# A change to a kernel

A Trainium2 kernel in raw Bass for eight cores. Each change is traced through the code before it is run; then its result is given, and at the end why.

## The inputs

The reference program's inputs, by name, type and shape, before any split over the cores:

~~~text
L0_attn_hidden_states: float32 [8, 2048, 1024]
L0_attn_Wq: float32 [256, 1024]
L0_attn_Wk: float32 [256, 1024]
L0_attn_Wv: float32 [1024, 1024]
L0_attn_Wo: float32 [1024, 1024]
L0_attn_g_weight: float32 [64]
L0_ffn_W1: float32 [4096, 1024]
L0_ffn_b1: float32 [4096]
L0_ffn_W2: float32 [1024, 4096]
L0_ffn_b2: float32 [1024]
~~~

## The kernel

This version passes the check below. Parts that the changes do not touch are left out, as marked.

~~~python
import contextlib
import math
import numpy as np
import concourse.bass as bass
import concourse.mybir as mybir
from concourse.bass_utils import run_bass_kernel_spmd
F32 = mybir.dt.float32
BF16 = mybir.dt.bfloat16
AF = mybir.ActivationFunctionType
ALU = mybir.AluOpType
AX = mybir.AxisListType.X
T = 2048
D = 1024
E = 64
FF = 4096
NT = 16
KD = 8
NI = 32
NJ = 32
SC = 1.0 / math.sqrt(32.0)
BI = 4.0 / math.sqrt(32.0)
KB = 1024
SBUF_BASE = 16512
EMPTIED_BY = {"q": "D", "k": "D", "qk": "D", "qg": "A", "qv": "AD", "s": "A",
              "vk": "AD", "v": "A", "kx": "A", "q2": "A", "vv": "A", "v1": "A", "t": "A",
              "wo": "D", "th": "D"}
TH_SLOT = 26
def ln_tile(i):
    return {0: 5, 1: 6, 2: 8, 3: 9}.get(i, i + 7 if i <= 8 else None)
LN_LATE = {0: 4, 2: 7, 4: 10}
def turned_first(i):
    t = ln_tile(i - 1) if i else None
    return () if t is None else (t,)
def turned_late(i):
    return (LN_LATE[i],) if i in LN_LATE else ()
def own_unit(n):
    if 16 <= n < 28:
        return ("kx", n)
    return ("v", n) if n % 16 == 15 else ("vk", n)
def side_unit(i):
    B, ph = i // 4, i % 4
    if i < 16:
        base = 16 + 4 * (B - 1)
        if B == 0:
            return (None, None, ("qk", 1), ("qg", 1))[ph]
        return (("vv", base), ("qk", B + 1), ("qv", B + 1), ("v1", base + 3))[ph]
    elif B < 7 and ph in (1, 2):
        return (("qk", "qg")[ph - 1], B + 1)
    return None
def side_value(B):
    return 16 + 4 * (B - 2) + 2
def value_unit(n):
    if not 16 <= n < 28:
        return own_unit(n)
    m, r = divmod(n - 16, 4)
    return (("vv", n), ("vv", n - 1), ("qv", m + 2), ("v1", n))[r]
def square_unit(B):
    return ("qv" if 2 <= B <= 4 else "qg", B)
N_FIRST = 17
N_SETUP = 26
# ... lines 61 to 79 left out
UNITS = unit_table()
UID = {u: n for n, u in enumerate(UNITS)}
A_DONE = []
D_DONE = []
# ... lines 84 to 86 left out
PAIR_NO = [(n - UID[("s", 31)]) % 2 for n in range(len(UNITS))]
# ... lines 88 to 91 left out
LAST_ON_PAIR = [max([m for m in range(n) if PAIR_NO[m] == PAIR_NO[n]], default=None)
                for n in range(len(UNITS))]
LOADS = [("a1", n) for n in range(16)] + [("t1", n) for n in range(12)]
# ... lines 95 to 97 left out
LID = {x: n for n, x in enumerate(LOADS)}
STG = [n % 2 for n in range(28)] + [None] * (len(LOADS) - 28)
# ... lines 100 to 103 left out
ORD = [STG[:n + 1].count(STG[n]) for n in range(len(LOADS))]
GP_Q = {3: 1, 6: 2, 10: 3, 14: 4, 18: 5, 22: 6, 26: 7}
GP_LOADS = {8: [0, 1], 25: [16], 26: [17], 30: [18]}
# ... lines 107 to 110 left out
T_PE = 4
# ... lines 112 to 114 left out
def updates(i):
    return i + 1 if i < 15 else i
NU = 16
NG = 2 * NU
PRODUCTS = ("P1", "P7", "P5", "P6", "P2", "P4", "P3")
def up_order():
    order = []
    for g in range(NG):
        for name in PRODUCTS:
            if name not in ("P7", "P4"):
                order.append((g, name))
            elif g >= 2:
                order.append((g - 1, name))
        if g == 0:
            order += [(0, "P7"), (0, "P4")]
    return order + [(NG - 1, "P7"), (NG - 1, "P4")]
UP_NO = {x: n + 1 for n, x in enumerate(up_order())}
DOWN_NO = {}
for _q in (0, 1):
    for _b in ("C11", "C12", "C21", "C22"):
        DOWN_NO[(_q, _b)] = len(DOWN_NO) + 1
for _q in range(2, 8):
    for _b in ("P1", "P5", "P6", "P2", "P7", "P3", "P4"):
        DOWN_NO[(_q, _b)] = len(DOWN_NO) + 1
OUT = []
for _q in range(8):
    _a, _b = 8 * (_q // 4) + _q % 4, 8 * (_q // 4) + 4 + _q % 4
    if _q < 2:
        OUT += [("C11", _a, 0), ("C12", _a, 1), ("C21", _b, 0), ("C22", _b, 1)]
    else:
        OUT += [("C11", _a, 0), ("C22", _b, 1), ("C12", _a, 1), ("C21", _b, 0)]
def out_no(q, name):
    return 4 * q + [x[0] for x in OUT[4 * q:4 * q + 4]].index(name)
LAST_OF = {"C11": "P2", "C22": "P7", "C12": "P3", "C21": "P4"}
ROW_SUM_AT = {21: "T1", 23: "T2", 25: "T4", 27: "T3"}
SIGN_AT = {20: 0, 22: 1, 24: 2, 26: 3, 28: 4, 30: 5}
def build_program():
    nc = bass.Bass("TRN2", target_bir_lowering=False)
    x_d = nc.dram_tensor("x", [T, D], F32, kind="ExternalInput").ap()
    wqk_d = nc.dram_tensor("wqk", [2, 128, KD, 256], F32, kind="ExternalInput").ap()
    wv_d = nc.dram_tensor("wv", [2, KD, 128, 512], F32, kind="ExternalInput").ap()
    wo_d = nc.dram_tensor("wo", [KD, 2, 128, 512], F32, kind="ExternalInput").ap()
    g_d = nc.dram_tensor("g128", [128, 1], F32, kind="ExternalInput").ap()
    w1_d = nc.dram_tensor("w1r", [16, 4, 128, 512], F32, kind="ExternalInput").ap()
    b1_d = nc.dram_tensor("b1r", [128, 32], F32, kind="ExternalInput").ap()
    w2_d = nc.dram_tensor("w2r", [16, 4, 128, 512], F32, kind="ExternalInput").ap()
    b2_d = nc.dram_tensor("b2r", [1, D], F32, kind="ExternalInput").ap()
    out_d = nc.dram_tensor("out", [T, D], F32, kind="ExternalOutput").ap()
    res_scr = nc.dram_tensor("res_scr", [T, D], F32, kind="Internal").ap()
    h_scr = nc.dram_tensor("h_scr", [NJ, 128, 4, 256], BF16, kind="Internal").ap()
    def at(name, shape, dt, off_kb):
        return nc.alloc_sbuf_tensor_at(name, shape, dt,
                                       offset=SBUF_BASE + int(off_kb * KB))
# ... lines 168 to 173 left out
    tx = {("T1", 0): at("tx10", [128, 4, 4, 128], BF16, 60),
          ("T2", 0): at("tx20", [128, 4, 4, 128], BF16, 76),
          ("T4", 0): at("tx40", [128, 4, 4, 128], BF16, 200),
          ("T1", 1): at("tx11", [128, 4, 4, 128], BF16, 84),
          ("T2", 1): at("tx21", [128, 4, 4, 128], BF16, 88),
          ("T4", 1): at("tx41", [128, 4, 4, 128], BF16, 48)}
    hP = [at("hP0", [128, 4, 16, 2, 128], BF16, 148),
          at("hP1", [128, 4, 16, 2, 128], BF16, 116)]
    hst = at("hst", [128, 2, 1024], BF16, 80)
    s5 = at("s5", [128, 2, 512], F32, 180)
    u2 = at("u2", [128, 2, 512], F32, 184)
# ... lines 185 to 195 left out
    res = at("res", [128, 4, 512], F32, 36)
# ... lines 197 to 223 left out
    KX = at("KX", [128, 8, 64], BF16, 196.5)
# ... lines 225 to 231 left out
    C_G, C_EPS, C_BI, C_Z, C_O, C_J = 0, 1, 2, 3, 4, 12
# ... lines 233 to 235 left out
    C_ST = 80
    C_MV = 104
    C_SD = 108
    C_RC = 110
    C_SS = 112
    C_SR = 128
    C_RI = 144
    C_ONES = 256
    def cc(col, n=1):
        return consts[:, col:col + n]
    nc.const_aps.register(F32, 0.0, cc(C_Z))
    nc.const_aps.register(F32, 1.0, cc(C_O))
    pSS = nc.alloc_psum_tensor("pSS", [128, 1024], F32)
    pST = nc.alloc_psum_tensor("pST", [128, 1024], F32)
    pY = nc.alloc_psum_tensor("pY", [128, 1024], F32)
    pW = nc.alloc_psum_tensor("pW", [128, 1024], F32)
    def set_of(g):
        return (pSS, pST) if g == 0 or g % 2 else (pW, pY)
    def set_before(g):
        return {0: None, 1: 0, 2: None}.get(g, g - 2)
    def up_bank(g, name):
        v, w = set_of(g)
        return {"C11": v[:, 0:512], "C12": v[:, 512:1024],
                "C21": w[:, 0:512], "C22": w[:, 512:1024]}[name]
    def down_bank(q, name):
        v, w = (pSS, pST) if q % 2 else (pW, pY)
        return {"C11": v[:, 0:512], "C12": v[:, 512:1024],
                "C21": w[:, 0:512], "C22": w[:, 512:1024]}[name]
    def h_part(q, u, par, half):
        return hP[u // 8][:, q % 4, 2 * (u % 8) + par, half, :]
    def h_parts(q, jh, par, half):
        return hP[jh][:, q % 4, par:16:2, half, :]
    def bank(key, half=0):
        t = (pSS, pW, pY)[PAIR_NO[UID[key]]]
        return t[:, 512 * half:512 * half + 512]
    def banks(key):
        return (pSS, pW, pY)[PAIR_NO[UID[key]]][:]
    ctx = contextlib.ExitStack()
    def S(name):
        return ctx.enter_context(nc.semaphore(name))
    class Ring:
        def __init__(self, name, k):
            self.s = [S(f"{name}{n}") for n in range(k)]
        def inc(self, dma, i):
            dma.then_inc(self.s[i % len(self.s)], 16)
        def wait_done(self, e, i):
            e.wait_ge(self.s[i % len(self.s)], 16 * (i // len(self.s) + 1))
    dC = S("dC"); dB2 = S("dB2"); dX = Ring("dX", 4); dA2 = Ring("dA2", 3)
    dQK = [S("dQK0"), S("dQK1")]; dV0 = [S("dV0a"), S("dV0b")]; dV1 = [S("dV1a"), S("dV1b")]; dWO = S("dWO")
    dQS = S("dQS"); dQP = S("dQP"); dQR = S("dQR"); dYT = Ring("dYT", 2); dXS = Ring("dXS", 2)
    dRS = Ring("dRS", 3); dRL = Ring("dRL", 4); dO = Ring("dO", 4)
    dL = [S(f"dL{n}") for n in range(6)]
    sIO = S("sIO"); gMK = S("gMK"); sMS = S("sMS"); sSU = S("sSU")
    sLB = S("sLB"); sLA = S("sLA"); sLS = S("sLS"); sLR = S("sLR"); sXN = S("sXN")
    pWU = S("pWU"); pYD = S("pYD"); pU = S("pU")
    pTH = S("pTH"); pT = S("pT"); pP = S("pP"); pD = S("pD")
    aT = S("aT"); aW = S("aW"); aYS = S("aYS"); aRS = S("aRS"); aS0 = S("aS0")
    sA1 = S("sA1"); sA1D = S("sA1D"); sA2 = [S("sA2a"), S("sA2d")]; sSG = S("sSG"); sRW = S("sRW"); aG = S("aG")
    aSD = S("aSD"); aS5 = S("aS5"); aU2 = S("aU2")
    aDS = S("aDS"); aD5 = S("aD5"); aDU = S("aDU")
    dQM = S("dQM"); dW = S("dW"); dKF = S("dKF"); dRD = S("dRD"); dRC = S("dRC")
    dNM = S("dNM"); dS1 = S("dS1"); sTR = S("sTR"); sTH = S("sTH"); sTC = S("sTC")
    sWOG = S("sWOG"); sT1 = S("sT1"); sT2 = S("sT2"); sTA = S("sTA")
    dRB = S("dRB"); dRX = S("dRX"); dOE = S("dOE"); dRU = S("dRU")
    dC12 = S("dC12"); dC22 = S("dC22"); sTS = S("sTS")
    sWA = S("sWA"); sWS = S("sWS"); sTW = S("sTW"); sTWA = S("sTWA"); sHA = S("sHA")
    sH = {"S1": S("sH1"), "S2": S("sH2"), "S3": S("sH3"), "S4": S("sH4")}
    dHS = [S("dHS0"), S("dHS1")]; dHL = Ring("dHL", 2)
    def load_done(e, key):
        n = LID[key]
        e.wait_ge(dL[STG[n]], 16 * ORD[n])
    def unit_filled(e, key):
        e.wait_ge(pWU, UID[key] + 1)
    def unit_emptied(e, key):
        if "A" in EMPTIED_BY[key[0]]:
            e.wait_ge(aW, A_DONE[UID[key]])
        if "D" in EMPTIED_BY[key[0]]:
            e.wait_ge(dW, D_DONE[UID[key]])
    def bank_free(e, key):
        m = LAST_ON_PAIR[UID[key]]
        if m is not None:
            unit_emptied(e, UNITS[m])
    def q_ready(e, B):
        unit_emptied(e, ("qk" if B else "q", B))
    def k_ready(e, B):
        unit_emptied(e, ("qk" if B else "k", B))
    TURN = (pW, pSS, pST, pY)
    def product(e, g, name):
        e.wait_ge(pP, UP_NO[(g, name)])
    def down_product(e, q, name):
        e.wait_ge(pD, DOWN_NO[(q, name)])
    def evicted(e, q, name):
        e.wait_ge(dOE, out_no(q, name) + 1)
    def turned(e, t):
        if t < T_PE:
            e.wait_ge(aT, t + 1)
        else:
            unit_emptied(e, ("t", t))
    Q_SHARE = 4
    def values(n):
        return v2[:, n - 16, :] if 16 <= n < 28 else vk[:, n % 2, 0:512]
    def q_block(e, B, heads, done):
        q_ready(e, B)
        for h in heads:
            e.dma_start(out=qblk[16 * h:16 * h + 16, B % 2, h, :],
                        in_=qkT[16 * h:16 * h + 16, B % 2, 0, :]).then_inc(done, 16)
    def sync_stream(e):
        def x_in(t):
            dX.inc(e.dma_start(out=xr[:, t % 4, :],
                               in_=x_d[t * 128:(t + 1) * 128, :]), t)
        def x_next(t):
            e.wait_ge(sXN, t + 1)
            if t == 0:
                e.wait_ge(dQK[0], 16)
            elif t <= 2:
                e.wait_ge(dV0[t - 1], 16)
            if t + 4 < NT:
                x_in(t + 4)
# ... lines 354 to 357 left out
        def q_raw(B):
            q_ready(e, B)
            for g in range(2):
                e.dma_start(out=qf1[64:128, B % 2, g, :],
                            in_=qkT[64 * g:64 * g + 64, B % 2, 0, :]).then_inc(dQR, 16)
        def y_out(i):
            e.wait_ge(dNM, i + 1)
            if i >= 2:
                dYT.wait_done(e, i - 2)
            dYT.inc(e.dma_start(
                out=yT[:, i % 16, 4 * (i // 16):4 * (i // 16) + 4, :],
                in_=ytm[:, i % 2, :].rearrange("p (b i) -> p b i", b=4, i=128),
                transpose=True), i)
        def res_out(c):
            unit_emptied(e, ("wo", 16 + c))
            dRS.inc(e.dma_start(out=res_scr[c * 128:(c + 1) * 128, :],
                                in_=rst[:, c % 3, :]), c)
        for t in range(3):
# ... lines 376 to 393 left out
        for c in (13, 14, 15):
            res_out(c)
        def a2_in(n):
            if n >= 3:
                e.wait_ge(sA2[(n - 3) % 2], (n - 3) // 2 + 1)
            else:
                unit_filled(e, ("wo", 31))
            dA2.inc(e.dma_start(
                out=stg2[n % 3][:].rearrange("p (m f) -> p m f", m=4, f=512),
                in_=w2_d[n].rearrange("m p f -> p m f")), n)
        def spill(u):
            for par in range(2):
                e.wait_ge(aG, 2 * (2 * u + 1) + 1 + par)
                e.dma_start(out=h_scr[2 * u + par].rearrange("p k x -> p (k x)"),
                            in_=hst[:, par, :]).then_inc(dHS[par], 16)
        for n in range(3):
            a2_in(n)
        for f in range(2, NG + 1):
            if 3 <= f < 16:
                a2_in(f)
            if f % 2 == 0:
                spill((f - 2) // 2)
        def res_in(n):
            name, t, dh = OUT[n]
            if n >= 4:
                dO.wait_done(e, n - 4)
            dRL.inc(e.dma_start(out=res[:, n % 4, :],
                                in_=res_scr[t * 128:(t + 1) * 128,
                                            dh * 512:(dh + 1) * 512]), n)
            if n >= 2:
                e.wait_ge(dRX, n - 1)
            dXS.inc(e.dma_start(out=xs[:, n % 2, :],
                                in_=x_d[t * 128:(t + 1) * 128,
                                        dh * 512:(dh + 1) * 512]), n)
        def final_out(n):
            name, t, dh = OUT[n]
            e.wait_ge(dOE, n + 1)
            dO.inc(e.dma_start(out=out_d[t * 128:(t + 1) * 128,
                                         dh * 512:(dh + 1) * 512],
                               in_=res[:, n % 4, :]), n)
        def h_in(q):
            for jh in range(2):
                dHL.inc(e.dma_start(
                    out=hP[jh][:, q % 4, :, :, :].rearrange("p j h t -> p j (h t)"),
                    in_=h_scr[16 * jh:16 * jh + 16, :, q % 4, :].rearrange(
                        "j p x -> p j x")), 2 * (q - 4) + jh)
        e.wait_ge(sT2, 16)
        for c in (13, 14, 15):
            dRS.wait_done(e, c)
        for par in range(2):
            e.wait_ge(dHS[par], 16 * NU)
        for n in range(3):
            res_in(n)
        for n in range(32):
            if n in (0, 4, 12, 16):
                q = {0: 0, 4: 1, 12: 2, 16: 3}[n]
                down_product(e, q, "C22" if q < 2 else "P4")
                h_in(q + 4)
            final_out(n)
            if n + 3 < 32:
                res_in(n + 3)
        for n in range(28, 32):
            dO.wait_done(e, n)
    def gp_stream(e):
        e.iota(tio[:].rearrange("p a b -> p (a b)"), [[1, 128]], base=0,
               channel_multiplier=-1,
               allow_small_or_imprecise_dtypes=True).then_inc(sIO, 1)
# ... lines 461 to 480 left out
        def wo_in(n):
            e.dma_start(
                out=wo[:, 2 * n:2 * n + 2, :].rearrange("p k (h f) -> p (k h) f",
                                                        h=2, f=512),
                in_=wo_d[2 * n:2 * n + 2].rearrange("k h p f -> p (k h) f")
            ).then_inc(dWO, 16)
        def load(n):
            kind, u = LOADS[n]
            before = [m for m in range(n) if STG[m] == STG[n]]
            if before:
                was, wu = LOADS[before[-1]]
                if was == "a1" and wu in A1_DVE:
                    e.wait_ge(sA1D, A1_DVE.index(wu) + 1)
                elif was == "a1":
                    e.wait_ge(sA1, A1_ACT.index(wu) + 1)
                else:
                    e.wait_ge({"t1": sT1, "t2": sT2}[was], wu + 1)
            if kind == "t2" and u < 2:
                e.wait_ge(sA2[1], 7 + u)
            if kind == "t2" and u in (8, 9):
                product(e, NG - 1, "P4")
            src = w1_d[u] if kind in ("a1", "t1") else w2_d[u]
            e.dma_start(out=stg[STG[n]][:].rearrange("p (m f) -> p m f", m=4, f=512),
                        in_=src.rearrange("m p f -> p m f")).then_inc(dL[STG[n]], 16)
# ... lines 505 to 519 left out
            if i == 10:
                e.dma_start(out=b2bc[:], in_=b2_d.broadcast_to([128, D])).then_inc(dB2, 16)
            for n in GP_LOADS.get(i, []):
                load(n)
        for n in range(19, len(LOADS)):
            load(n)
    def vec_stream(e):
        su = [0]
        def pub(ins):
            su[0] += 1
            ins.then_inc(sSU, 1)
        def fence():
            e.wait_ge(sSU, su[0])
        def ln_a(t):
            dX.wait_done(e, t)
            s6 = C_ST + 12 * (t % 2)
            e.bn_stats(cc(s6, 6), xr[:, t % 4, 0:512]).then_inc(sLB, 1)
            e.bn_stats(cc(s6 + 6, 6), xr[:, t % 4, 512:1024]).then_inc(sLB, 1)
            e.wait_ge(sLB, 2 * t + 2)
            e.bn_aggr(cc(C_MV + 2 * (t % 2), 2), cc(s6, 12)).then_inc(sLA, 1)
        def ln_b(t):
            e.wait_ge(sLS, t + 1)
            e.reciprocal(cc(C_RC + t % 2), cc(C_SD + t % 2)).then_inc(sLR, 1)
            if t >= T_PE + 2:
                unit_filled(e, ("t", t - 2))
            elif t >= 2:
                e.wait_ge(pT, t - 1)
            e.wait_ge(sLR, t + 1)
            e.tensor_scalar(xn_tm[:, t % 2, :], xr[:, t % 4, :],
                            cc(C_MV + 2 * (t % 2)), cc(C_RC + t % 2),
                            ALU.subtract, ALU.mult).then_inc(sXN, 1)
# ... lines 551 to 610 left out
        def empty_first(kind, half):
            unit_filled(e, (kind, 0))
            e.tensor_copy(qkT[:, 0, half, :], bank((kind, 0))).then_inc(dW, 1)
        def empty_qk(B):
            unit_filled(e, ("qk", B))
            e.tensor_copy(qkT[:, B % 2, :, :].rearrange("p a t -> p (a t)"),
                          banks(("qk", B))).then_inc(dW, 1)
        def empty_kx(n):
            key = own_unit(n)
            if key[0] == "vk":
                unit_filled(e, key)
                e.tensor_copy(vk[:, n % 2, 512:1024], bank(key, 1)).then_inc(dW, 1)
        def empty_v(B):
            unit_filled(e, ("qv", B))
            e.tensor_copy(values(side_value(B)), bank(("qv", B), 1)).then_inc(dW, 1)
# ... lines 626 to 657 left out
        def rms_and_scale(i):
            b = i % 2
            e.wait_ge(aRS, i + 1)
            ri = cc(C_RI + 8 * b, 8)
            e.reciprocal(ri, cc(C_SR + 8 * b, 8)).then_inc(dRC, 1)
            if i >= 2:
                dYT.wait_done(e, i - 2)
            e.wait_ge(dRC, i + 1)
            e.tensor_tensor(
                ytm[:, b, :].rearrange("p (h f) -> p h f", h=8, f=E),
                pY[:, 512 * b:512 * b + 512].rearrange("p (h f) -> p h f", h=8, f=E),
                ri.unsqueeze(2).broadcast_to([128, 8, E]), ALU.mult).then_inc(dNM, 1)
        def square_sums(i):
            b = i % 2
            e.wait_ge(aYS, i + 1)
            e.tensor_reduce(cc(C_SS + 8 * b, 8),
                            ysq[:].rearrange("p (h f) -> p h f", h=8, f=E),
                            AX, ALU.add).then_inc(dRD, 1)
        def empty_wo(i):
            c = i - 16
            unit_filled(e, ("wo", i))
            if c >= 3:
                dRS.wait_done(e, c - 3)
            if c == 0:
                e.wait_ge(dB2, 16)
            e.tensor_tensor(rst[:, c % 3, :], banks(("wo", i)), b2bc[:],
                            ALU.add).then_inc(dW, 1)
        def abs_sum(key, col):
            load_done(e, key)
            e.tensor_reduce(cc(col), stg[STG[LID[key]]][:], AX, ALU.add,
                            apply_absolute_value=True).then_inc(sA1D, 1)
        def sum_part(i):
            if i in A1_SLOT and A1_SLOT.index(i) in A1_DVE:
                n = A1_SLOT.index(i)
                abs_sum(("a1", n), C_A1 + n)
        def abs_sum2(n):
            dA2.wait_done(e, n)
            e.tensor_reduce(cc(C_A2 + n), stg2[n % 3][:], AX, ALU.add,
                            apply_absolute_value=True).then_inc(sA2[1], 1)
        def threshold(src, n, col):
            e.tensor_scalar(cc(C_TH), src, 1.0 / (FF * D), 1e-8, ALU.mult,
                            ALU.max).then_inc(sTH, 1)
            e.wait_ge(sTH, n + 1)
            e.tensor_scalar(cc(col), cc(C_TH), 0.5, None, ALU.mult).then_inc(sTC, 1)
            e.tensor_scalar(cc(col + 1), cc(C_TH), -0.5, None,
                            ALU.mult).then_inc(sTC, 1)
            e.wait_ge(sTC, 2 * n + 2)
        tern = [0]
        def ternary(dst, key, col, done, part=slice(0, 2048)):
            load_done(e, key)
            src = stg[STG[LID[key]]][:, part]
            dst = dst[:, part]
            e.tensor_single_scalar(dst, src, cc(col + 1), ALU.is_lt).then_inc(sTA, 1)
            tern[0] += 1
            e.wait_ge(sTA, tern[0])
            last = e.scalar_tensor_tensor(dst, src, cc(col), dst, ALU.is_gt,
                                          ALU.subtract)
            if part.stop == 2048:
                last.then_inc(done, 1)
        def ternary1(u, part=slice(0, 2048)):
            if u == 1:
                unit_filled(e, own_unit(31))
            if u == 2:
                for c in (13, 14, 15):
                    dRS.wait_done(e, c)
            if u >= 3:
                product(e, 2 * (u - 3) + 1, "P4")
            ternary(w1c[u % 3][:, 0:4, :].rearrange("p m f -> p (m f)"),
                    ("t1", u), C_T1, sT1, part)
        def sums1(u):
            w = w1c[u % 3]
            e.wait_ge(sT1, u + 1)
            e.tensor_tensor(w[:, 4, :], w[:, 2, :], w[:, 3, :], ALU.add).then_inc(sWA, 1)
            e.wait_ge(sWA, 2 * u + 1)
            e.tensor_tensor(w[:, 5, :], w[:, 4, :], w[:, 0, :],
                            ALU.subtract).then_inc(sWA, 1)
            e.tensor_tensor(w[:, 2, :], w[:, 0, :], w[:, 2, :], ALU.subtract)
            e.wait_ge(sWA, 2 * u + 2)
            e.tensor_tensor(w[:, 6, :], w[:, 1, :], w[:, 5, :],
                            ALU.subtract).then_inc(sWS, 1)
        def ternary2(u):
            load_done(e, ("t2", u))
            e.wait_ge(sSG, u + 1)
            dst = wr[u][:].rearrange("p j f -> p (j f)")
            e.scalar_tensor_tensor(dst, stg[STG[LID[("t2", u)]]][:], cc(C_T2), dst,
                                   ALU.is_gt, ALU.min).then_inc(sT2, 1)
# ... lines 744 to 762 left out
        def add12(g):
            product(e, g, "P3")
            e.wait_ge(aU2, g + 1)
            b = up_bank(g, "C12")
            e.tensor_tensor(b, b, u2[:, g % 2, :], ALU.add).then_inc(dC12, 1)
        def add22(g):
            product(e, g, "P7")
            e.wait_ge(aS5, g + 1)
            m = set_before(g)
            if m is not None:
                e.wait_ge(aG, 2 * m + 2)
            e.tensor_tensor(up_bank(g, "C22"), up_bank(g, "C21"), s5[:, g % 2, :],
                            ALU.add).then_inc(dC22, 1)
# ... lines 776 to 783 left out
        for i in range(NI):
            B = i // 4
# ... lines 786 to 855 left out
        for g in range(2, NG):
# ... lines 857 to 872 left out
            if g == 19:
                e.wait_ge(pTH, 1)
                threshold(up_bank(19, "C22")[:, 0:1], 1, C_T2)
            if g in SIGN_AT:
                ternary2(SIGN_AT[g])
        add22(NG - 1)
        add12(NG - 1)
        def sums2(u, name):
            t1, t2, t4 = (tw[k][:, u, :] for k in ("T1", "T2", "T4"))
            w = wr[u]
            if name == "T1":
                e.wait_ge(sT2, u + 1)
                e.tensor_tensor(t1, w[:, 1, :], w[:, 0, :], ALU.subtract).then_inc(sTWA, 1)
            elif name == "T2":
                e.wait_ge(sTWA, u + 1)
                e.tensor_tensor(t2, w[:, 3, :], t1, ALU.subtract).then_inc(sTW, 1)
            elif name == "T3":
                e.tensor_tensor(w[:, 1, :], w[:, 3, :], w[:, 1, :],
                                ALU.subtract).then_inc(sTW, 1)
            else:
                e.tensor_tensor(t4, w[:, 2, :], t2, ALU.subtract).then_inc(sTW, 1)
        hs = [0]
        def own_sum(ins):
            hs[0] += 1
            ins.then_inc(sHA, 1)
        def sums_h(q, name):
            if q >= 4:
                for jh in range(2):
                    dHL.wait_done(e, 2 * (q - 4) + jh)
            if q > 2:
                down_product(e, q - 1, {"S1": "P5", "S2": "P6", "S4": "P3",
                                        "S3": "P6"}[name])
            e.wait_ge(sHA, hs[0])
            for jh in range(2):
                a11, a12 = (h_parts(q, jh, par, 0) for par in range(2))
                a21, a22 = (h_parts(q, jh, par, 1) for par in range(2))
                s1, s2, s4 = (hS[k][:, 8 * jh:8 * jh + 8, :] for k in ("S1", "S2", "S4"))
                if name == "S1":
                    ins = e.tensor_tensor(s1, a21, a22, ALU.add)
                elif name == "S2":
                    ins = e.tensor_tensor(s2, s1, a11, ALU.subtract)
                elif name == "S3":
                    ins = e.tensor_tensor(a21, a11, a21, ALU.subtract)
                else:
                    ins = e.tensor_tensor(s4, a12, s2, ALU.subtract)
                own_sum(ins)
            e.wait_ge(sHA, hs[0])
            e.sem_inc(sH[name], 1)
        done = 0
        for u in range(len(SIGN_AT), NU):
            ternary2(u)
            while done * 10 < 16 * (u - 5):
                sums2(done, "T1")
                sums2(done, "T2")
                done += 1
        for name in ("S1", "S2", "S3", "S4"):
            sums_h(2, name)
        def out_part(n):
            q = n // 4
            name, t, dh = OUT[n]
            r = res[:, n % 4, :]
            dRL.wait_done(e, n)
            dXS.wait_done(e, n)
            e.tensor_tensor(r, r, xs[:, n % 2, :], ALU.add).then_inc(dRX, 1)
            e.wait_ge(dRX, n + 1)
            if q >= 2 and name == "C22":
                e.wait_ge(aD5, q - 1)
                e.tensor_tensor(r, r, ds5[:], ALU.add).then_inc(dRU, 1)
                e.wait_ge(dRU, 2 * (q - 2) + 1)
            if q >= 2 and name == "C12":
                e.wait_ge(aDU, q - 1)
                e.tensor_tensor(r, r, du2[:], ALU.add).then_inc(dRU, 1)
                e.wait_ge(dRU, 2 * (q - 2) + 2)
            down_product(e, q, name if q < 2 else LAST_OF[name])
            src = "C21" if q >= 2 and name == "C22" else name
            e.tensor_tensor(r, down_bank(q, src), r, ALU.add).then_inc(dOE, 1)
        for n in range(8):
            out_part(n)
        for u in range(NU):
            sums2(u, "T3")
        for u in range(NU):
            sums2(u, "T4")
        for q in range(2, 8):
            more = q + 1 < 8
            if more:
                sums_h(q + 1, "S1")
                sums_h(q + 1, "S2")
                sums_h(q + 1, "S3")
            out_part(4 * q)
            out_part(4 * q + 1)
            out_part(4 * q + 2)
            if more:
                sums_h(q + 1, "S4")
            out_part(4 * q + 3)
    def sca_stream(e):
        e.wait_ge(sSU, 4)
        e.activation(cc(C_J), cc(C_Z), AF.Sqrt)
        def ln_sqrt(t):
            e.wait_ge(sLA, t + 1)
            e.activation(cc(C_SD + t % 2), cc(C_MV + 2 * (t % 2) + 1), AF.Sqrt,
                         bias=cc(C_EPS)).then_inc(sLS, 1)
        def empty_own(n):
            key = own_unit(n)
            unit_filled(e, key)
            if key[0] in ("vk", "v"):
                ins = e.copy(vk[:, n % 2, 0:512], bank(key))
            else:
                ins = e.copy(vk[:, n % 2, 512:1024], bank(key))
            ins.then_inc(aW, 1)
        def empty_turned(t):
            unit_filled(e, ("t", t))
            e.copy(xnT[:, t, :, :].rearrange("p k f -> p (k f)"),
                   banks(("t", t))).then_inc(aW, 1)
        def features_q(n):
            unit_filled(e, ("q2", n))
            e.activation(qf0[:, n % 2, :, :].rearrange("p h f -> p (h f)"),
                         banks(("q2", n)), AF.Square).then_inc(aW, 1)
# ... lines 990 to 1002 left out
        def rms_sqrt(i):
            e.wait_ge(dRD, i + 1)
            e.activation(cc(C_SR + 8 * (i % 2), 8), cc(C_SS + 8 * (i % 2), 8), AF.Sqrt,
                         scale=1.0 / E, bias=cc(C_EPS)).then_inc(aRS, 1)
        def abs_sum(key, col, done):
            load_done(e, key)
            buf = stg[STG[LID[key]]][:]
            e.activation(buf, buf, AF.Abs, accum_out=cc(col)).then_inc(done, 1)
        def sum_part(i):
            if i in A1_SLOT and A1_SLOT.index(i) in A1_ACT:
                n = A1_SLOT.index(i)
                abs_sum(("a1", n), C_A1 + n, sA1)
        def turn_out(t):
            e.wait_ge(pT, t + 1)
            e.copy(xnT[:, t, :, :].rearrange("p k f -> p (k f)"),
                   TURN[t][:]).then_inc(aT, 1)
# ... lines 1019 to 1061 left out
        def seed(g):
            product(e, g, "P1")
            if g == 2:
                unit_emptied(e, ("wo", 30))
            elif g:
                e.wait_ge(aG, 2 * set_before(g) + 2)
            e.copy(up_bank(g, "C21"), up_bank(g, "C11")).then_inc(aSD, 1)
        def keep5(g):
            product(e, g, "P5")
            if g >= 2:
                e.wait_ge(dC22, g - 1)
            e.copy(s5[:, g % 2, :], up_bank(g, "C12")).then_inc(aS5, 1)
        def keep_u2(g):
            product(e, g, "P6")
            if g >= 2:
                e.wait_ge(dC12, g - 1)
            e.copy(u2[:, g % 2, :], up_bank(g, "C21")).then_inc(aU2, 1)
        def gelu(g, par):
            u, p = g // 2, g % 2
            j = 2 * u + par
            if par:
                product(e, g, "P4")
                e.wait_ge(dC22, g + 1)
            else:
                e.wait_ge(dC12, g + 1)
            if p and u:
                e.wait_ge(dHS[par], 16 * u)
            if p:
                dst = hst[:, par, :].rearrange("p (k h t) -> p h k t", k=4, h=2, t=128)
            else:
                dst = hP[j // 16][:, :, j % 16, :, :].rearrange("p k h t -> p h k t")
            e.activation(dst, set_of(g)[par][:].rearrange("p (h k t) -> p h k t",
                                                          h=2, k=4, t=128),
                         AF.Gelu, bias=cc(C_B1 + j)).then_inc(aG, 1)
        def abs_sum2(n):
            dA2.wait_done(e, n)
            buf = stg2[n % 3][:]
            e.activation(buf, buf, AF.Abs, accum_out=cc(C_A2 + n)).then_inc(sA2[0], 1)
        def sign2(u):
            load_done(e, ("t2", u))
            if u == 0:
                e.wait_ge(sTC, 4)
                e.wait_ge(sA2[0], 8)
                e.wait_ge(sA2[1], 8)
            if u == 3:
                for c in (13, 14, 15):
                    dRS.wait_done(e, c)
            if u in (4, 5):
                e.wait_ge(sT2, 4)
            elif u in (6, 7):
                e.wait_ge(sT2, 3)
            elif u >= 8:
                product(e, NG - 1, "P4")
            if u == 15:
                for par in range(2):
                    e.wait_ge(dHS[par], 16 * NU)
            e.activation(wr[u][:].rearrange("p j f -> p (j f)"),
                         stg[STG[LID[("t2", u)]]][:], AF.Sign,
                         bias=cc(C_T2)).then_inc(sSG, 1)
        seed(0)
        keep5(0)
        rms_sqrt(31)
        e.wait_ge(dC, 32)
        keep_u2(0)
        gelu(0, 0)
        gelu(0, 1)
        seed(1)
        keep5(1)
        keep_u2(1)
        for g in range(2, NG):
            seed(g)
            if g % 2 and 3 <= g <= 17:
                abs_sum2(g - 3)
            if g in SIGN_AT:
                sign2(SIGN_AT[g])
            keep5(g)
            gelu(g - 1, 0)
            keep_u2(g)
            gelu(g - 1, 1)
        gelu(NG - 1, 0)
        gelu(NG - 1, 1)
        for u in range(len(SIGN_AT), NU):
            sign2(u)
        for q in range(2, 8):
            down_product(e, q, "P1")
            evicted(e, q - 2, "C21")
            e.copy(down_bank(q, "C21"), down_bank(q, "C11")).then_inc(aDS, 1)
            down_product(e, q, "P5")
            if q > 2:
                evicted(e, q - 1, "C22")
            else:
                e.wait_ge(dC22, NG)
            e.copy(ds5[:], down_bank(q, "C12")).then_inc(aD5, 1)
            down_product(e, q, "P6")
            if q > 2:
                evicted(e, q - 1, "C12")
            else:
                e.wait_ge(dC22, NG)
            e.copy(du2[:], down_bank(q, "C21")).then_inc(aDU, 1)
    def ten_stream(e):
        def proj_q_or_k(dst, B, o):
            hf, t0 = B // 4, 4 * (B % 4)
            for kd in range(KD):
                mm = e.matmul(dst, wqk[:, hf, kd, o:o + 128],
                              xnT[:, t0:t0 + 4, kd, :],
                              start=(kd == 0), stop=(kd == KD - 1))
            return mm
        def proj_v(dst, n):
            hf, c = n // 16, n % 16
            for sem in (dV0, dV1)[hf]:
                e.wait_ge(sem, 16)
            turned(e, c)
            for kd in range(KD):
                mm = e.matmul(dst, xnT[:, c, kd, :], wv[:, hf, kd, :],
                              start=(kd == 0), stop=(kd == KD - 1))
            return mm
# ... lines 1178 to 1190 left out
        def spread_q(n):
            key = ("q2", n)
            B, c4 = n // 4, n % 4
            bank_free(e, key)
            q_ready(e, B)
            for h in range(8):
                mm = e.matmul(banks(key)[:, 128 * h:128 * h + 128],
                              L0[:, h, :, :].rearrange("p o i -> p (o i)"),
                              qkT[:, B % 2, 0, 128 * c4:128 * c4 + 128],
                              start=True, stop=True)
            mm.then_inc(pWU, 1)
        def turn(dst, t):
            e.wait_ge(sXN, t + 1)
            for kd in range(KD):
                mm = e.matmul(dst[:, 128 * kd:128 * kd + 128],
                              xn_tm[:, t % 2, 128 * kd:128 * kd + 128], ident[:],
                              start=True, stop=True)
            return mm
        def turn_unit(t):
            bank_free(e, ("t", t))
            turn(banks(("t", t)), t).then_inc(pWU, 1)
        def first(kind, o):
            key = (kind, 0)
            if kind == "q":
                e.wait_ge(dQK[0], 16)
                for t in range(4):
                    turned(e, t)
            proj_q_or_k(bank(key), 0, o).then_inc(pWU, 1)
# ... lines 1219 to 1283 left out
        def y_within(i):
            b = i % 2
            yb = pY[:, 512 * b:512 * b + 512]
            e.wait_ge(gMK, i + 1)
            for h in range(8):
                mm = e.matmul(yb[:, E * h:E * h + E], Am[:, b, h, :],
                              values(i)[:, E * h:E * h + E], start=False, stop=True,
                              skip_group_check=True)
            mm.then_inc(pYD, 1)
# ... lines 1293 to 1323 left out
        for t in range(T_PE):
            turn(TURN[t][:], t).then_inc(pT, 1)
        first("q", 0)
        first("k", 128)
# ... lines 1328 to 1365 left out
        def up(g, name):
            u, p = g // 2, g % 2
            m = set_before(g)
            if name == "P1":
# ... lines 1370 to 1374 left out
                else:
                    e.wait_ge(aG, 2 * m + 1)
            elif name == "P5":
                e.wait_ge(sWS, u + 1)
# ... lines 1379 to 1388 left out
            elif name == "P2" and g == 19:
                e.wait_ge(aG, 2 * m + 2)
                e.wait_ge(sTR, 2)
                e.matmul(up_bank(g, "C22")[:, 0:1], consts[:, C_ONES:C_ONES + 128],
                         cc(C_S2), start=True, stop=True).then_inc(pTH, 1)
            dst = up_bank(g, {"P1": "C11", "P2": "C11", "P5": "C12", "P3": "C12",
                              "P6": "C21", "P7": "C21", "P4": "C21"}[name])
            blk = {"P1": 0, "P2": 1, "P3": 6, "P4": 3, "P5": 4, "P6": 5, "P7": 2}[name]
            a, b = slice(8 * p, 8 * p + 4), slice(8 * p + 4, 8 * p + 8)
            for kd in range(4):
# ... lines 1399 to 1408 left out
                mm = e.matmul(dst, w1c[u % 3][:, blk, 128 * kd:128 * kd + 128], rows,
                              start=(kd == 0 and name in ("P1", "P5")),
                              stop=(kd == 3), skip_group_check=True)
            mm.then_inc(pP, 1)
        for g in range(NG):
            for name in PRODUCTS:
                if name not in ("P7", "P4"):
                    up(g, name)
                elif g >= 2:
                    up(g - 1, name)
            if g == 0:
                proj_out(29)
                up(0, "P7")
                proj_out(30)
                up(0, "P4")
                proj_out(31)
        up(NG - 1, "P7")
        def plain(q, u):
            e.wait_ge(sT2, u + 1)
            if u == 0:
                e.wait_ge(aG, 2 * NG - 2 + 2 * q)
            for par in range(2):
                for half in range(2):
                    for dh in range(2):
                        name = (("C11", "C12"), ("C21", "C22"))[half][dh]
                        mm = e.matmul(down_bank(q, name), h_part(q, u, par, half),
                                      wr[u][:, 2 * par + dh, :],
                                      start=(u == 0 and par == 0),
                                      stop=(u == NU - 1 and par == 1),
                                      skip_group_check=True)
                        if u == NU - 1 and par == 1:
                            mm.then_inc(pD, 1)
        for blk in range(4):
            for q in range(2):
                for u in range(4 * blk, 4 * blk + 4):
                    plain(q, u)
                    if q == 0 and u == 0:
                        up(NG - 1, "P4")
        def down(q, name):
            if name == "P1":
                evicted(e, q - 2, "C11")
                if q >= 4:
                    for jh in range(2):
                        dHL.wait_done(e, 2 * (q - 4) + jh)
            elif name == "P5":
                evicted(e, q - 2, "C12")
                e.wait_ge(sH["S1"], q - 1)
            elif name == "P6":
                e.wait_ge(aDS, q - 1)
                e.wait_ge(sH["S2"], q - 1)
            elif name == "P7":
                e.wait_ge(aDU, q - 1)
                e.wait_ge(sH["S3"], q - 1)
            elif name == "P3":
                e.wait_ge(aD5, q - 1)
                e.wait_ge(sH["S4"], q - 1)
            elif name == "P4":
                evicted(e, q, "C22")
            dst = down_bank(q, {"P1": "C11", "P2": "C11", "P5": "C12", "P3": "C12",
                                "P6": "C21", "P7": "C21", "P4": "C21"}[name])
            for u in range(NU):
                if q == 2 and name in ("P6", "P7", "P4"):
                    e.wait_ge(sTW, u + 1 + {"P6": 0, "P7": 16, "P4": 32}[name])
                elif q == 2 and name == "P5":
                    e.wait_ge(sTWA, u + 1)
                cols = {"P1": wr[u][:, 0, :], "P2": wr[u][:, 2, :], "P3": wr[u][:, 3, :],
                        "P7": wr[u][:, 1, :], "P5": tw["T1"][:, u, :],
                        "P6": tw["T2"][:, u, :], "P4": tw["T4"][:, u, :]}[name]
                rows = {"P1": h_part(q, u, 0, 0), "P2": h_part(q, u, 1, 0),
                        "P4": h_part(q, u, 1, 1), "P7": h_part(q, u, 0, 1),
                        "P5": hS["S1"][:, u, :], "P6": hS["S2"][:, u, :],
                        "P3": hS["S4"][:, u, :]}[name]
                mm = e.matmul(dst, rows, cols,
                              start=(u == 0 and name in ("P1", "P5")),
                              stop=(u == NU - 1), skip_group_check=True)
            mm.then_inc(pD, 1)
        for q in range(2, 8):
            for name in ("P1", "P5", "P6", "P2", "P7", "P3", "P4"):
                down(q, name)
    with ctx:
# ... lines 1489 to 1495 left out
def kernel(L0_attn_hidden_states, L0_attn_Wq, L0_attn_Wk, L0_attn_Wv,
           L0_attn_Wo, L0_attn_g_weight, L0_ffn_W1, L0_ffn_b1, L0_ffn_W2,
           L0_ffn_b2):
    def f32(a):
        return np.asarray(a, dtype=np.float32)
    def packed(a):
        return np.ascontiguousarray(a)
# ... lines 1503 to 1508 left out
    g128 = packed(np.tile(f32(L0_attn_g_weight), 2).reshape(128, 1))
# ... lines 1510 to 1520 left out
    res = run_bass_kernel_spmd(nc, in_maps, core_ids=list(range(8)))
# ... lines 1522 to 1525 left out
~~~

## The check

Each version is built for the chip and then run in the instruction-level simulator with its race detector on. The run must end, and the outputs must be finite and agree with the reference within bounds. A version can fail by a data race, a semaphore race, a deadlock, NaN or inf, wrong values, a read of memory that it has not written, or a refusal by the build. The simulator fills memory that was never written with NaN and refuses most reads of bytes that still belong to an earlier tile.

## Change 1, to the kernel above

~~~diff
--- before.py
+++ after.py
@@ -147,7 +147,7 @@
     return 4 * q + [x[0] for x in OUT[4 * q:4 * q + 4]].index(name)
 LAST_OF = {"C11": "P2", "C22": "P7", "C12": "P3", "C21": "P4"}
 ROW_SUM_AT = {21: "T1", 23: "T2", 25: "T4", 27: "T3"}
-SIGN_AT = {20: 0, 22: 1, 24: 2, 26: 3, 28: 4, 30: 5}
+SIGN_AT = {20: 0, 22: 1, 24: 2, 26: 3, 28: 4, 29: 5, 30: 6, 31: 7}
 def build_program():
     nc = bass.Bass("TRN2", target_bir_lowering=False)
     x_d = nc.dram_tensor("x", [T, D], F32, kind="ExternalInput").ap()
@@ -288,7 +288,7 @@
     sIO = S("sIO"); gMK = S("gMK"); sMS = S("sMS"); sSU = S("sSU")
     sLB = S("sLB"); sLA = S("sLA"); sLS = S("sLS"); sLR = S("sLR"); sXN = S("sXN")
     pWU = S("pWU"); pYD = S("pYD"); pU = S("pU")
-    pTH = S("pTH"); pT = S("pT"); pP = S("pP"); pD = S("pD")
+    pTH = S("pTH"); pT = S("pT"); pP = S("pP"); pD = S("pD"); pDU = S("pDU")
     aT = S("aT"); aW = S("aW"); aYS = S("aYS"); aRS = S("aRS"); aS0 = S("aS0")
     sA1 = S("sA1"); sA1D = S("sA1D"); sA2 = [S("sA2a"), S("sA2d")]; sSG = S("sSG"); sRW = S("sRW"); aG = S("aG")
     aSD = S("aSD"); aS5 = S("aS5"); aU2 = S("aU2")
@@ -401,18 +401,8 @@
             dA2.inc(e.dma_start(
                 out=stg2[n % 3][:].rearrange("p (m f) -> p m f", m=4, f=512),
                 in_=w2_d[n].rearrange("m p f -> p m f")), n)
-        def spill(u):
-            for par in range(2):
-                e.wait_ge(aG, 2 * (2 * u + 1) + 1 + par)
-                e.dma_start(out=h_scr[2 * u + par].rearrange("p k x -> p (k x)"),
-                            in_=hst[:, par, :]).then_inc(dHS[par], 16)
-        for n in range(3):
+        for n in range(16):
             a2_in(n)
-        for f in range(2, NG + 1):
-            if 3 <= f < 16:
-                a2_in(f)
-            if f % 2 == 0:
-                spill((f - 2) // 2)
         def res_in(n):
             name, t, dh = OUT[n]
             if n >= 4:
@@ -425,33 +415,11 @@
             dXS.inc(e.dma_start(out=xs[:, n % 2, :],
                                 in_=x_d[t * 128:(t + 1) * 128,
                                         dh * 512:(dh + 1) * 512]), n)
-        def final_out(n):
-            name, t, dh = OUT[n]
-            e.wait_ge(dOE, n + 1)
-            dO.inc(e.dma_start(out=out_d[t * 128:(t + 1) * 128,
-                                         dh * 512:(dh + 1) * 512],
-                               in_=res[:, n % 4, :]), n)
-        def h_in(q):
-            for jh in range(2):
-                dHL.inc(e.dma_start(
-                    out=hP[jh][:, q % 4, :, :, :].rearrange("p j h t -> p j (h t)"),
-                    in_=h_scr[16 * jh:16 * jh + 16, :, q % 4, :].rearrange(
-                        "j p x -> p j x")), 2 * (q - 4) + jh)
         e.wait_ge(sT2, 16)
-        for c in (13, 14, 15):
+        for c in range(13, 16):
             dRS.wait_done(e, c)
-        for par in range(2):
-            e.wait_ge(dHS[par], 16 * NU)
-        for n in range(3):
+        for n in range(32):
             res_in(n)
-        for n in range(32):
-            if n in (0, 4, 12, 16):
-                q = {0: 0, 4: 1, 12: 2, 16: 3}[n]
-                down_product(e, q, "C22" if q < 2 else "P4")
-                h_in(q + 4)
-            final_out(n)
-            if n + 3 < 32:
-                res_in(n + 3)
         for n in range(28, 32):
             dO.wait_done(e, n)
     def gp_stream(e):
@@ -523,6 +491,15 @@
                 load(n)
         for n in range(19, len(LOADS)):
             load(n)
+        for par in range(2):
+            e.wait_ge(dHS[par], 16 * NU)
+        for q in range(4):
+            down_product(e, q, "C22" if q < 2 else "P4")
+            for jh in range(2):
+                dHL.inc(e.dma_start(
+                    out=hP[jh][:, q, :, :, :].rearrange("p j h t -> p j (h t)"),
+                    in_=h_scr[16 * jh:16 * jh + 16, :, q, :].rearrange(
+                        "j p x -> p j x")), 2 * q + jh)
     def vec_stream(e):
         su = [0]
         def pub(ins):
@@ -887,6 +864,10 @@
                 e.wait_ge(sTWA, u + 1)
                 e.tensor_tensor(t2, w[:, 3, :], t1, ALU.subtract).then_inc(sTW, 1)
             elif name == "T3":
+                if u == NU - 1:
+                    down_product(e, 1, "C22")
+                else:
+                    e.wait_ge(pDU, u + 1)
                 e.tensor_tensor(w[:, 1, :], w[:, 3, :], w[:, 1, :],
                                 ALU.subtract).then_inc(sTW, 1)
             else:
@@ -921,12 +902,14 @@
         done = 0
         for u in range(len(SIGN_AT), NU):
             ternary2(u)
-            while done * 10 < 16 * (u - 5):
+            while done < 2 * (u - 7):
                 sums2(done, "T1")
                 sums2(done, "T2")
                 done += 1
         for name in ("S1", "S2", "S3", "S4"):
             sums_h(2, name)
+        for u in range(NU):
+            sums2(u, "T4")
         def out_part(n):
             q = n // 4
             name, t, dh = OUT[n]
@@ -946,12 +929,12 @@
             down_product(e, q, name if q < 2 else LAST_OF[name])
             src = "C21" if q >= 2 and name == "C22" else name
             e.tensor_tensor(r, down_bank(q, src), r, ALU.add).then_inc(dOE, 1)
-        for n in range(8):
+        for n in range(4):
             out_part(n)
         for u in range(NU):
             sums2(u, "T3")
-        for u in range(NU):
-            sums2(u, "T4")
+        for n in range(4, 8):
+            out_part(n)
         for q in range(2, 8):
             more = q + 1 < 8
             if more:
@@ -1118,6 +1101,17 @@
             e.activation(wr[u][:].rearrange("p j f -> p (j f)"),
                          stg[STG[LID[("t2", u)]]][:], AF.Sign,
                          bias=cc(C_T2)).then_inc(sSG, 1)
+        def spill(g, par):
+            if g % 2:
+                e.wait_ge(aG, 2 * g + 1 + par)
+                e.dma_start(out=h_scr[g - 1 + par].rearrange("p k x -> p (k x)"),
+                            in_=hst[:, par, :]).then_inc(dHS[par], 16)
+        def final_out(n):
+            name, t, dh = OUT[n]
+            e.wait_ge(dOE, n + 1)
+            dO.inc(e.dma_start(out=out_d[t * 128:(t + 1) * 128,
+                                         dh * 512:(dh + 1) * 512],
+                               in_=res[:, n % 4, :]), n)
         seed(0)
         keep5(0)
         rms_sqrt(31)
@@ -1130,6 +1124,7 @@
         keep_u2(1)
         for g in range(2, NG):
             seed(g)
+            spill(g - 2, 1)
             if g % 2 and 3 <= g <= 17:
                 abs_sum2(g - 3)
             if g in SIGN_AT:
@@ -1137,12 +1132,19 @@
             keep5(g)
             gelu(g - 1, 0)
             keep_u2(g)
+            spill(g - 1, 0)
             gelu(g - 1, 1)
         gelu(NG - 1, 0)
+        spill(NG - 1, 0)
         gelu(NG - 1, 1)
+        spill(NG - 1, 1)
         for u in range(len(SIGN_AT), NU):
             sign2(u)
+        for n in range(4):
+            final_out(n)
         for q in range(2, 8):
+            if q > 2:
+                final_out(4 * q - 1)
             down_product(e, q, "P1")
             evicted(e, q - 2, "C21")
             e.copy(down_bank(q, "C21"), down_bank(q, "C11")).then_inc(aDS, 1)
@@ -1158,6 +1160,9 @@
             else:
                 e.wait_ge(dC22, NG)
             e.copy(du2[:], down_bank(q, "C21")).then_inc(aDU, 1)
+            for n in range(4 if q == 2 else 4 * q, 4 * q + 3):
+                final_out(n)
+        final_out(31)
     def ten_stream(e):
         def proj_q_or_k(dst, B, o):
             hf, t0 = B // 4, 4 * (B % 4)
@@ -1438,6 +1443,8 @@
                                       skip_group_check=True)
                         if u == NU - 1 and par == 1:
                             mm.then_inc(pD, 1)
+            if q == 1 and u < NU - 1:
+                mm.then_inc(pDU, 1)
         for blk in range(4):
             for q in range(2):
                 for u in range(4 * blk, 4 * blk + 4):
@@ -1468,7 +1475,7 @@
                                 "P6": "C21", "P7": "C21", "P4": "C21"}[name])
             for u in range(NU):
                 if q == 2 and name in ("P6", "P7", "P4"):
-                    e.wait_ge(sTW, u + 1 + {"P6": 0, "P7": 16, "P4": 32}[name])
+                    e.wait_ge(sTW, u + 1 + {"P6": 0, "P4": 16, "P7": 32}[name])
                 elif q == 2 and name == "P5":
                     e.wait_ge(sTWA, u + 1)
                 cols = {"P1": wr[u][:, 0, :], "P2": wr[u][:, 2, :], "P3": wr[u][:, 3, :],
~~~

### Trace

1. The hunks in order.
   - `SIGN_AT` gains `29: 5, 30: 6, 31: 7`, so `sign2`/`ternary2` of 5, 6 and 7 move (wr[5..7], sSG, sT2).
   - Semaphore pDU is added.
   - Sync loses the spills (hst, dHS), `final_out` (dO), `h_in` (dHL) and the dHS wait. Its `a2_in` and `res_in` calls become plain loops.
   - Pool gains the `h_in` loads after its loads.
   - Vector T3 gains waits on pDU or pD.
   - The T1/T2 pacing changes, T4 moves before `out_part(0)`, and T3 moves between `out_part(3)` and `out_part(4)`.
   - Scalar gains `spill` and `final_out`.
   - PE increments pDU in `plain(1, u)`, and the sTW offsets of P4 and P7 are swapped.

2. SIGN_AT: its length is now 8, so both tail loops run `range(8, 16)` and each u appears once per engine. Scalar at g=28 runs sign2(4), needing sT2>=4; ternary2(3) is at g=26. At g=30 and 31, sign2(6) and sign2(7) need sT2>=3, long met. Could sign2(7) wait for a load stuck behind the load of tile 8, which waits `product(e, NG - 1, "P4")`? Pool loads are in list order; if t2 tiles are listed in rising u, tile 7 comes first. A slot's previous t2 user is then at most tile 6, whose ternary2 is at Vector g=30, fed by sign2(6) at Scalar g=30. No cycle shows, but the LOADS and STG lines are left out.

3. Does the earlier write of wr[6] and wr[7] hit memory still in use? The old position followed gelu(31, 1), hence P4 of 31. The code distinguishes `u in (6, 7): sT2 >= 3` from `u >= 8: product(NG-1, P4)`, and keeps the latter although position already implied it. That suggests 6 and 7 lie on a staging slot only. The wr addresses are left out, so this stays the residual uncertainty.

4. `a2_in`: n>=3 waits `sA2[(n-3)%2] >= (n-3)//2+1`. For n=3 that is sA2[0]>=1, for n=4 sA2[1]>=1, for n=15 sA2[0]>=7. Each covers the last reader of the stg2 slot, so the pacing by f was never the guard.

5. Spills: is each odd g spilled once, after its gelu?
   - At g=2, spill(1,0) waits aG>=3, set by the gelu(1,0) just before it. At g=3, spill(1,1) waits aG>=4. At the end come spill(31,0) with aG>=63 and spill(31,1) with aG>=64. Even g does nothing.
   - Row `g - 1 + par` equals 2u+par.
   - gelu(3,0) at g=4 waits dHS[0]>=16, whose DMA went out at g=2; gelu(3,1) waits for the one issued at g=3. Each bank sees 16 spills, so 256 is reached.
   - The next spill follows a gelu that waited on the previous one, so dHS never has two in flight per parity. The DMA page says a Scalar-issued DMA is HWDGE, which is legal for hst to DRAM.

6. The removed dHS wait on Sync: could res or xs land on hst before the spill reads it? Sync waits `sT2, 16`. ternary2(15) waits sSG>=16, and sign2(15) waits dHS 256 on both parities. The order is kept transitively. Pool waits dHS itself before reading h_scr.

7. Pool `h_in`: q runs 0..3, writes hP slot q, reads h_scr part q, and its ring index 2q+jh equals the old 2(q'-4)+jh. It waits pD 4, 8, then P4 of 2 and of 3 (15 and 22). PE matmuls complete in program order, so the slot's PE readers are done. The Vector readers S1..S4 are done too, since P3 waited sH S4 and P7 waited S3. Two loads per dHL semaphore can be in flight, because nothing orders h_in(1) after the completion of h_in(0). The DMA page warns of exactly that for shared semaphores. The old code issued both on Sync with the same gap, so the exposure is not new in kind, but the queue is; how the detector treats Pool DMAs is not shown.

8. T3 in place over `w[:, 1, :]`: its PE readers before T3 are plain(0,u) and plain(1,u). PE runs blocks of four u, q=0 then q=1, so the pDU increments come at u=0,1,2,3,4.. in rising order. T3(0) waits pDU>=1, T3(7) waits 8, T3(14) waits 15. T3(15) waits pD>=8, since u=15 has no pDU increment. The increment sits on the last matmul of that plain, after q=0's read. This closes.

9. sTW: T2 gives 1..16, T4 17..32, T3 33..48. PE waits u+1 for P6, u+17 for P4, u+33 for P7, which match. The pacing `done < 2 * (u - 7)` gives 2 at u=8, 8 at u=11, 16 at u=15, so all T2 are issued. The old counts were 5, 10, 16, so no tile is written sooner.

10. T4 early: does it read t2 while T2 is still in the pipe? The Vector page says the drain does not make a same-engine read-after-write safe. Between them sums_h waits sHA on instructions issued after the last T2, and Vector's queue is strict FIFO, so T2 has finished. Could T4's target still be read elsewhere? By then ternary2(15) is past, so sSG 16, P4 of 31, dHS and the rst outputs of 13..15 (sign2(3)) are done. PE is left reading only wr and hP. It closes except for the unprinted address.

11. Deadlock in the tail. Scalar issues final 0..3, then at q=2 the three copies, then 4..10; at q=3 it issues 11, copies, 12..14; at q=7 27, copies, 28..30; then 31. All 32 appear once.
    - Vector out_part(4) needs res_in(4), which needs dO of 0: issued before Scalar waits on P1 of 2.
    - Before final_out(4), Scalar needs P1, P5 and P6 of q=2. P6 needs aDS 1, S2 and T2, all available.
    - out_part(8) needs res_in(8), hence final_out(4), issued after du2. Vector is then behind sums_h(3, S1..S3), needing P5 and P6 only.
    - final_out(9) needs P7: aDU 1, S3, T3, available. final_out(10) needs P3 of 2: aD5 1 and S4, available. final_out(11) needs P4, which waits dOE>=10, then out_part(11).
    - At q=3 the copy waits dOE>=7 and P1 of 3; P6 of 3 waits aDS 2, ahead of any final that needs it. The middle and last trips repeat this, and Sync's last wait is met by final_out(31).

12. Tail semaphores: final_out(n) follows out_part(n), which waited dRL n, whose load waited dO n-4, so dO and dRL reuse is ordered. dXS is guarded by dRX>=n-1. PE matmuls carry at most pD or pDU, never both.

13. Weighing: every printed line closes. The riskiest new access is T3 over wr[u], closed by `e.wait_ge(pDU, u + 1)`. Remaining risk lies in the hidden address of wr[6..7], the hidden load order, and the two-in-flight dHL on Pool. The forecast is a pass.

Verdict before the run: it passes the check (chance of passing: 83 in 100).

### Result

The version failed with a semaphore race.

~~~text
SemaphoreRace: DVE (I-7000) waits for semaphore $207 dHL0 >= 16, which can be met by Pool (I-8715) (incremented it to 16) and also by Pool (I-8718) (incremented it to 32): on hardware the wait may pass after either.
~~~

## Trying a fix

Step 7 found this fault: on dHL0, I-8715 is the Pool load with q=0, jh=0 and I-8718 the one with q=1. The repair must order each load after its predecessor's completion, on both ring semaphores; the Pool issue point covers Vector's and PE's waits.

~~~diff
--- before.py
+++ after.py
@@ -497,4 +497,6 @@
             down_product(e, q, "C22" if q < 2 else "P4")
             for jh in range(2):
+                if q:
+                    dHL.wait_done(e, 2 * q - 2 + jh)
                 dHL.inc(e.dma_start(
                     out=hP[jh][:, q, :, :, :].rearrange("p j h t -> p j (h t)"),
~~~

Before load q, Pool waits for 16*q on dHL[jh], so the increment to 16*(q+1) follows every increment that an earlier wait counts. Those counts come from Pool's own issued DMAs, so no cycle is added. No address or total changes. The remaining risk is a race hidden by this message, such as the early T4 writes or the moved sign2 tiles at addresses that are left out. Chance of passing: 88 in 100.

The patched version passed the check.

The run confirms that the added Pool waits remove the reported race and that nothing else in the check fails; it was not run on a chip. The patch cures the fault: each load follows the completion of the previous load on its semaphore. That order is sufficient but not the only one, as "must" in the attempt suggests: a load ordered after the waits that count its predecessor would be safe as well. It gives up any overlap between successive loads of one ring semaphore. Pool's printed stream ends with this loop, so it holds back no other Pool work. No other printed place needs the same mend.

## Why change 1 failed

The deciding rule is that, where DMAs share a semaphore, a wait for the count of an earlier one is safe from a later one's increment only when that increment is ordered after the wait, or after the increments that the wait counted. Pool's waits on pD count matmuls, and between a load and the one just before it they give neither order. The Trainium skill's DMA page gives the hardware side: each engine adds its own +1, so a second DMA in flight can fill the count before the first has landed.

Before the change, the Sync loop's waits on dO stood between successive loads and likely supplied that order.

A chip is exposed too: Vector sums or PE matmuls could read hP bytes not yet landed. Whether the timing would bring that about was not run.

The trace in hindsight. Step 7 reached the place and named the hazard, then let it go with "The old code issued both on Sync with the same gap, so the exposure is not new in kind". The gap was not the same.

The removed Sync loop issued the loads at n=0, 4, 12 and 16. After the load at n=0 it issued `final_out(0)`; at n=1, `res_in(4)` ran `dO.wait_done(e, 0)`, before the load at n=4. By the DMA page, a semaphore increment lands only after every earlier write of that SDMA engine. That 128-partition store uses all 16 engines, so its full count implies the earlier load's increments. This is likely what protected the passing kernel; the message does not say so. The later pairs had such waits as well.

The patched version puts a direct wait on dHL between the loads instead. Step 13 lists the dHL risk after "every printed line closes", though step 7 closed it on no line.

To carry over. When DMAs sharing a semaphore move to another queue, list the completion waits that stood between them on the old one, those on other DMAs' semaphores included. For each pair, check that the later DMA is still ordered after the earlier one's completion or after the waits that count it. If neither holds and a wait counts the earlier DMA without the later one, add one of these orders, for instance by a wait on the issuing engine, or give each DMA its own semaphore.
